# A change to a kernel

A Trainium2 kernel in Tile. Each change is traced through the code before it is run; then its result is given, and at the end why.

## The inputs

From the reference program:

~~~python
kernel_name = 'mk_hybrid_d1_jaxref_r8_52f1ac'
~~~

The reference program's inputs, by name, type and shape:

~~~text
L0_attn_a_x: float32 [1, 2048, 256]
L0_attn_a_Wq: float32 [256, 256]
L0_attn_a_bq: float32 [256]
L0_attn_a_Wk: float32 [64, 256]
L0_attn_a_bk: float32 [64]
L0_attn_a_Wv: float32 [64, 256]
L0_attn_a_bv: float32 [64]
L0_attn_a_Wo: float32 [256, 256]
L0_attn_a_bo: float32 [256]
L0_attn_b_Wq: float32 [256, 256]
L0_attn_b_Wk: float32 [256, 256]
L0_attn_b_Wv: float32 [256, 256]
L0_attn_b_Wo: float32 [256, 256]
L0_ffn_gate_W_packed: int32 [2048, 128]
L0_ffn_gate_scales: float32 [2048, 8]
L0_ffn_up_W_packed: int32 [2048, 128]
L0_ffn_up_scales: float32 [2048, 8]
L0_ffn_down_W_packed: int32 [256, 1024]
L0_ffn_down_scales: float32 [256, 64]
~~~

## The kernel

This version passes the check below. Parts that the changes do not touch are left out, as marked.

~~~python
from contextlib import ExitStack
from itertools import zip_longest
import concourse.bass as bass
import concourse.tile as tile
from concourse import mybir
from concourse._compat import with_exitstack
from concourse.masks import make_identity
F32 = mybir.dt.float32
F32R = mybir.dt.float32r
BF16 = mybir.dt.bfloat16
U8 = mybir.dt.uint8
U32 = mybir.dt.uint32
I32 = mybir.dt.int32
FP8 = mybir.dt.float8e4
AF = mybir.ActivationFunctionType
ALU = mybir.AluOpType
AX = mybir.AxisListType
PSUM = bass.MemoryType.PSUM
P = 128
S = 2048
D = 256
NH = 16
HD = 16
NKV = 4
NG = NH // 4
MLP = 2048
NFC = MLP // P
TB = 512
NB = S // TB
NT = TB // P
EPS = 1e-5
NEG = -(2.0 ** 127)
QK_SCALE = HD ** -0.5
GELU_A = 0.044715
GELU_C = 0.7978845608028654
VW = HD + 1
V_PAD = 32 - VW
def weave(main, side, rest=0):
    done = 0
    for n, step in enumerate(main):
        first, *second = step if isinstance(step, tuple) else (step,)
        first()
        want = min(len(side), -(-(n + 1) * len(side) // max(1, len(main) - rest)))
        while done < want:
            side[done]()
            done += 1
        for f in second:
            f()
    while done < len(side):
        side[done]()
        done += 1
def blend(a, b):
    keyed = [((n + 0.5) / len(a), 0, n, f) for n, f in enumerate(a)]
    keyed += [((n + 0.5) / len(b), 1, n, f) for n, f in enumerate(b)]
    return [f for *_, f in sorted(keyed, key=lambda k: k[:3])]
def cut(steps, n):
    while 0 < n < len(steps) and getattr(steps[n - 1], "open", False):
        n += 1
    return steps[:n], steps[n:]
def holding(f):
    f.open = True
    return f
# ... lines 63 to 88 left out
):
# ... lines 90 to 96 left out
    const = ctx.enter_context(tc.tile_pool(name="const", bufs=1))
    small = ctx.enter_context(tc.tile_pool(name="small", bufs=2))
    pre = ctx.enter_context(tc.tile_pool(name="pre", bufs=1))
    psum = ctx.enter_context(tc.tile_pool(name="psum", bufs=1, space=PSUM))
    dram = ctx.enter_context(tc.tile_pool(name="dram", bufs=1, space=bass.MemoryType.DRAM))
    def ps_s():
        return psum.tile([P, 2, 512], F32, tag="s", name="ps_s", bufs=3)
    def ps_av():
        return psum.tile([P, 512], F32, tag="av", name="ps_av")
    def ps_m():
        return psum.tile([P, 512], F32, tag="m", name="ps_m")
    xt = [const.tile([P, NT, D], F32, tag=f"x{b}", name=f"x{b}") for b in range(NB)]
    def load_x(b, part=slice(0, NT)):
        own = x[b * TB : (b + 1) * TB, :].rearrange("(t p) d -> p t d", p=P)
        nc.sync.dma_start(out=xt[b][:, part], in_=own[:, part])
    def load_w(parts, tag, pool, by):
        width = sum(w.shape[1] for w in parts)
        t = pool.tile([P, 2, width], F32, tag=tag, name=tag)
        at = 0
        for w in parts:
            n = w.shape[1]
            by.dma_start(
                out=t[:, :, at : at + n], in_=w.rearrange("(c p) n -> p c n", p=P)
            )
            at += n
        return t
    first_w = ctx.enter_context(ExitStack())
    once = first_w.enter_context(tc.tile_pool(name="once", bufs=1))
    cos_t = once.tile([P, S // P, HD], F32, tag="cos", name="cos_t")
    sin_t = once.tile([P, S // P, HD], F32, tag="sin", name="sin_t")
    def load_angles(part):
        for t, src in ((cos_t, rope_cos), (sin_t, rope_sin)):
            nc.sync.dma_start(
                out=t[:, part, :], in_=src.rearrange("(t p) d -> p t d", p=P)[:, part]
            )
# ... lines 132 to 134 left out
    bqkv = once.tile([P, D + 2 * 64], F32, tag="bqkv", name="bqkv")
    for src, at in ((bq, 0), (bk, D), (bv, D + 64)):
        n = src.shape[1]
        nc.sync.dma_start(out=bqkv[:, at : at + n], in_=src.broadcast_to([P, n]))
    wqkv_a = load_w([wq_a, wk_a, wv_a], "wqkv_a", once, nc.scalar)
    bo_t = once.tile([P, D], F32, tag="bo", name="bo_t")
    nc.scalar.dma_start(out=bo_t, in_=bo.broadcast_to([P, D]))
    for b in range(1, NB):
        load_x(b)
    load_angles(slice(NT, S // P))
    wo_first = load_w([wo_a], "wo", pre, nc.sync)
    wqkv_second = load_w([wq_b, wk_b, wv_b], "wqkv_b", const, nc.sync)
    neg_half = const.tile([P, NT], F32, tag="neg_half", name="neg_half")
    nc.gpsimd.memset(neg_half, -0.5)
    ident = const.tile([P, P], F32, tag="ident", name="ident")
    make_identity(nc, ident)
    ident_b = const.tile([P, P], BF16, tag="ident_b", name="ident_b")
    nc.vector.tensor_copy(ident_b, ident)
    mask_w = const.tile([P, 2, 2, P], BF16, tag="mask_w", name="mask_w")
    mask_t = const.tile([P, 2, 2, P // 2], BF16, tag="mask_t", name="mask_t")
    nothing = const.tile([P, TB], BF16, tag="nothing", name="nothing")
    nc.vector.memset(nothing, 0.0)
    sel = const.tile([P, 2, P], BF16, tag="sel", name="sel")
    m_pad = const.tile([P, NT, 2, 64], BF16, tag="m_pad", name="m_pad")
    nrot = D + 64
    w_swap = once.tile([P, 2, nrot], F32, tag="w_swap", name="w_swap")
    b_swap = once.tile([P, nrot], F32, tag="b_swap", name="b_swap")
    bias = once.tile([P, 3, 2], F32, tag="bias", name="bias")
    def swapped_columns():
        for dst, src in (
            (b_swap.unsqueeze(1), bqkv[:, :nrot].unsqueeze(1)), (w_swap, wqkv_a[:, :, :nrot])
        ):
            for to, of in ((0, 1), (1, 0)):
                nc.gpsimd.tensor_copy(
                    dst.rearrange("p c (f two) -> p c f two", two=2)[:, :, :, to],
                    src.rearrange("p c (f two) -> p c f two", two=2)[:, :, :, of],
                )
    def turned_biases():
        pt = ps_av()
        for c in range(3):
            n = min(P, nrot - c * P)
            for k, src in ((0, bqkv), (1, b_swap)):
                nc.tensor.matmul(
                    pt[:n, 2 * c + k : 2 * c + k + 1], lhsT=src[0:1, c * P : c * P + n],
                    rhs=ident[0:1, 0:1], start=True, stop=True,
                )
        nc.vector.tensor_copy(bias[:, :2], pt[:, :4].rearrange("p (c k) -> p c k", k=2))
        nc.vector.tensor_copy(bias[:64, 2], pt[:64, 4:6])
    def masks(pool):
        w_f = pool.tile([64, 2, 2, P], F32, tag="w_f", name="w_f")
        t_f = pool.tile([64, 2, 2, P // 2], F32, tag="t_f", name="t_f")
        nc.gpsimd.memset(w_f, 0.0)
        nc.gpsimd.memset(t_f, 0.0)
        def put(to, fill, compare, base, step, row=1):
            nc.gpsimd.affine_select(
                out=to, in_=to, pattern=[[step, to.shape[1]]], compare_op=compare, fill=fill,
                base=base, channel_multiplier=row,
            )
        def triangles():
            for kind, alone in ((0, 63), (1, 0)):
                for part in range(2):
                    put(t_f[:, kind, part, :], NEG, ALU.is_ge, 0, *((-1,) if kind == 0 else (1, -1)))
                part = 1 - kind
                put(t_f[:, kind, part, :], NEG, ALU.not_equal, -alone, 0)
                if kind == 0:
                    put(w_f[:, 0, 0, :64], 1.0, ALU.not_equal, 0, -1)
                    put(w_f[:, 0, 1, 64:127], 1.0, ALU.not_equal, 0, -1)
                    put(w_f[:, 0, 1, :64], 1.0, ALU.not_equal, -alone, 0)
                else:
                    put(w_f[:, 1, 1, 64:], 1.0, ALU.not_equal, 0, -1)
                    put(w_f[:, 1, 0, 1:64], 1.0, ALU.not_equal, -1, -1)
                    put(w_f[:, 1, 0, 64:], 1.0, ALU.not_equal, -alone, 0)
        def both_halves():
            for to, of in ((mask_w, w_f), (mask_t, t_f)):
                nc.vector.tensor_copy(to[:64], of)
                nc.sync.dma_start(out=to[64:], in_=to[:64])
        def picks():
            sel_f = pool.tile([P, 2, P], F32, tag="sel_f", name="sel_f")
            nc.gpsimd.memset(sel_f, 0.0)
            for p in range(2):
                for r in range(2):
                    for h in range(3):
                        nc.gpsimd.affine_select(
                            out=sel_f[:, p, :], in_=sel_f[:, p, :], pattern=[[0, P]],
                            compare_op=ALU.not_equal, fill=1.0, base=-(64 * r + 3 * p + h),
                            channel_multiplier=1,
                        )
            nc.gpsimd.tensor_copy(sel, sel_f)
            nc.gpsimd.memset(m_pad, 0.0)
        return triangles, both_halves, picks
    wg = const.tile([P, 2, MLP], F32, tag="wg", name="wg")
    wu = const.tile([P, 2, MLP], F32, tag="wu", name="wu")
    wd_kept = dram.tile([P, NFC, D], F32, tag="wd_kept", name="wd_kept")
    def layernorm_steps(xb, held):
        def one(i):
            if i == 0:
                held["sums"] = small.tile([P, NT, 6], F32, tag="stats", name="stats")
                held["mv"] = small.tile([P, NT, 2], F32, tag="mv", name="mv")
            nc.vector.bn_stats(held["sums"][:, i, :], xb[:, i, :])
            nc.vector.bn_aggr(held["mv"][:, i, :], held["sums"][:, i, :])
        def root():
            ve = small.tile([P, NT], F32, tag="ve", name="ve")
            nc.vector.tensor_scalar(ve, held["mv"][:, :, 1], EPS, None, ALU.add)
            rstd = small.tile([P, NT], F32, tag="rstd", name="rstd")
            nc.gpsimd.tensor_tensor(rstd, ve, neg_half, ALU.pow)
            held["stats"] = (held["mv"], rstd)
        return [lambda i=i: one(i) for i in range(NT)] + [root]
    def normed(xb, i, stats):
        mv, rstd = stats
        xn = small.tile([P, D], F32, tag="xn", name="xn", bufs=4)
        nc.vector.tensor_scalar(
            xn, xb[:, i, :], mv[:, i, 0:1], rstd[:, i : i + 1], ALU.subtract, ALU.mult
        )
        return xn
    def new_xnT():
        return pre.tile([P, 2, TB], F32, tag="xnT", name="xnT", bufs=2)
    def dequant_steps(pool):
        def unpack(src, scale, results, done):
# ... lines 253 to 255 left out
            def load():
                q = pool.tile([P, TB], I32, tag="dq_q", name="dq_q", bufs=2)
                nc.sync.dma_start(out=q, in_=src) if len(src.shape) == 2 else nc.sync.dma_start(
                    out=q.rearrange("p (c h) -> p c h", h=D), in_=src
                )
                s = pool.tile([P, TB], F32, tag="dq_s", name="dq_s", bufs=2)
                for r in range(8):
                    rows = s[16 * r : 16 * (r + 1), :]
                    row = scale(r)
                    if len(row.shape) == 3:
                        rows = rows.rearrange("p (c h) -> p c h", h=D)
                    nc.gpsimd.dma_start(out=rows, in_=row.broadcast_to(list(rows.shape)))
                held["q"], held["s"] = q, s
            def lowest():
                b8 = pool.tile([P, TB], U8, tag="dq_b", name="dq_b")
                nc.gpsimd.tensor_copy(
                    b8, held["q"].bitcast(U8).rearrange("p (n k) -> p n k", k=4)[:, :, 0]
                )
                held["w"] = b8.bitcast(U32)
            def move(k):
                w = held["w"]
                t = pool.tile([P, n], U32, tag=f"dq_t{k}", name="dq_t")
                v = pool.tile([P, n], U32, tag=f"dq_v{k}", name="dq_v")
# ... lines 279 to 284 left out
                e = pool.tile([P, n], U32, tag=f"dq_e{k}", name="dq_e")
                nc.vector.tensor_tensor(e, t, v, ALU.bitwise_or)
                held[k] = e
            def scaled(k):
                to = results()[k]
                code, sc = held[k].bitcast(FP8), held["s"]
                if len(to.shape) == 3:
                    code = code.rearrange("p (c h) -> p c h", h=D)
                    sc = sc.rearrange("p (c h) -> p c h", h=D)
                nc.vector.scalar_tensor_tensor(to, code, 64.0, sc, ALU.mult, ALU.mult)
                if k == 1 and done:
                    done()
# ... lines 297 to 309 left out
        for k in range(4):
            cc = slice(2 * k, 2 * k + 2)
            held = {}
            def results(held=held):
                if not held:
                    held["t"] = pool.tile([P, 4, D], F32, tag="dq_d", name="dq_d")
                w = held["t"].rearrange("p (c b) h -> p b c h", b=2)
                return w[:, 0], w[:, 1]
            def done(held=held, k=k):
                nc.sync.dma_start(out=wd_kept[:, 4 * k : 4 * k + 4, :], in_=held["t"])
# ... lines 320 to 322 left out
        steps = pieces[0][:1]
# ... lines 324 to 326 left out
    class Attention:
        def __init__(self, first, wqkv):
            self.first, self.wqkv = first, wqkv
            self.kvh = NKV if first else NH
            self.npair = NKV if first else NH // 2
            self.krows = self.kvh * HD
            self.kT, self.vv, self.qT, self.mT, self.att = {}, {}, {}, {}, {}
            self.q_d, self.k_d = {}, {}
            self.owed, self.after = [], []
        def place(self, pool, b):
            kvh = self.kvh
            self.kT[b] = pool.tile([P, self.npair, TB], F32R, tag=f"kT{b}", name=f"kT{b}")
            v_b = pool.tile([P, NT, kvh * VW + V_PAD], F32, tag=f"v{b}", name=f"v{b}")
            nc.gpsimd.memset(v_b[:, :, kvh * VW :], 0.0)
            ones = v_b[:, :, : kvh * VW].rearrange("p t (h c) -> p t h c", c=VW)
            nc.gpsimd.memset(ones[:, :, :, HD : HD + 1], 1.0)
            self.vv[b] = v_b
        def prep_steps(self, b, alone=False, load=False, picks=None, amid=(), fill=None):
            first, wqkv, krows = self.first, self.wqkv, self.krows
            xb = xt[b]
            held = {}
            def norm(i):
                held["xn", i] = normed(xb, i, held["stats"])
            def add_bias():
                for i in range(NT):
                    nc.gpsimd.tensor_tensor(xb[:, i, :], xb[:, i, :], bo_t, ALU.add)
            def turn_x(n):
# ... lines 354 to 359 left out
                else:
                    pt = ps_m()
                for c in range(2):
                    for i in range(2):
                        nc.tensor.transpose(
                            pt[:, (2 * c + i) * P : (2 * c + i + 1) * P],
                            held["xn", 2 * n + i][:, c * P : (c + 1) * P], ident,
                        )
                nc.scalar.copy(
                    held["xnT"][:, :, 2 * n * P : 2 * (n + 1) * P],
                    pt.rearrange("p (c t) -> p c t", c=2),
                )
            def copies(k):
                if k == 0:
                    held["turns"] = self.wk.tile([P, 2, TB], F32, tag="turns", name="turns", bufs=1)
                table = (cos_t, sin_t)[k][:, b * NT : (b + 1) * NT, :]
                rep = self.wk.tile([P, NT, P // HD, HD], F32, tag="rep", name="rep")
                nc.gpsimd.tensor_copy(
                    rep, table.unsqueeze(2).broadcast_to([P, NT, P // HD, HD])
                )
                held["rep", k] = rep
            def turn_angles(k):
                if k == 0 and alone:
                    held["angles"] = ps_s()
                pt = held["angles"][:, k, :] if alone else ps_m()
                for i in range(NT):
                    nc.tensor.transpose(
                        pt[:, i * P : (i + 1) * P],
                        held["rep", k][:, i].rearrange("p h d -> p (h d)"), ident,
                    )
                nc.scalar.copy(held["turns"][:, k, :], pt)
            def project(pt, w, c, n):
                for kc in range(2):
                    nc.tensor.matmul(
                        pt[:n], lhsT=w[:, kc, c * P : c * P + n], rhs=held["xnT"][:, kc, :],
                        start=(kc == 0), stop=(kc == 1),
                    )
            def room(c, swapped):
                return ps_s()[:, 0, :] if alone else ps_m()
            def straight(c, n):
                pt = room(c, 0)
                project(pt, wqkv, c, n)
                plain, r = [
                    self.wk.tile([P, TB], F32, tag=f"r{k}", name="r", bufs=1 + k) for k in range(2)
                ]
                other = self.wk.tile([P, TB], F32, tag="r2", name="r", bufs=2)
                nc.scalar.activation(plain[:n], pt[:n], AF.Identity, bias=bias[:n, c, 0:1])
                for to, of in ((0, 1), (1, 0)):
                    nc.sync.dma_start(
                        out=other[:n].rearrange("(f two) t -> two f t", two=2)[to],
                        in_=plain[:n].rearrange("(f two) t -> two f t", two=2)[of],
                    )
                nc.vector.scalar_tensor_tensor(
                    r[:n], pt[:n], bias[:n, c, 0:1], held["turns"][:n, 0, :], ALU.add, ALU.mult,
                )
                held["straight", c] = r, other
            def rotated(c, n):
                r, other = held["straight", c]
                nc.vector.tensor_tensor(other[:n], other[:n], held["turns"][:n, 1, :], ALU.mult)
                nc.gpsimd.tensor_tensor(r[:n], r[:n], other[:n], ALU.add)
                held["of", c] = r
            def of_chunk(f, c):
                def step():
                    held["of"] = held["of", c]
                    f(c, krows if c == 2 else P)
                return step
            def pair(c, n):
                pt = held["pair", c] = ps_s()
                project(pt[:, 0, :], wqkv, c, n)
                project(pt[:, 1, :], w_swap, c, n)
            def rotated_pair(c, n):
                pt = held["pair", c]
                for swapped in range(2):
                    r = self.wk.tile([P, TB], F32, tag=f"r{swapped}", name="r", bufs=1 + swapped)
                    nc.vector.scalar_tensor_tensor(
                        r[:n], pt[:n, swapped, :], bias[:n, c, swapped : swapped + 1],
                        held["turns"][:n, swapped, :], ALU.add, ALU.mult,
                    )
                    held["r", swapped] = r
                r = self.wk.tile([P, TB], F32, tag="sum", name="sum", bufs=2)
                nc.vector.tensor_tensor(
                    r[:n], held["r", 0][:n], held["r", 1][:n], ALU.add
                )
                held["of"] = r
            def plain(c, n):
                held["of"] = room(c, 0)
                project(held["of"], wqkv, c, n)
            def high(c, n):
                h = pre.tile([P, TB], F32R, tag="high", name="high", bufs=2)
                nc.scalar.copy(h[:n], held["of"][:n])
                held["high"] = h
            def low(c, n):
                to = dram.tile([2, n, TB], F32, tag=f"h{first}{b}{c}", name="h")
                h = held["high"]
                lo = pre.tile([P, TB], F32R, tag="low", name="low", bufs=2)
                nc.sync.dma_start(out=to[0], in_=h[:n].bitcast(F32))
                nc.vector.tensor_tensor(
                    lo[:n], held["of"][:n], h[:n].bitcast(F32), ALU.subtract
                )
                nc.sync.dma_start(out=to[1], in_=lo[:n].bitcast(F32))
                held["halves", c] = (h, lo)
                (self.q_d if c < 2 else self.k_d)[b, c] = to
            def choices():
                nc.gpsimd.memset(picks.bitcast(F32), 0.0)
                for half in range(2):
                    for p in range(2):
                        to = picks[:, p, half].rearrange("k (r h c d) -> k r h c d", r=2, h=2, d=HD)
                        of = ident[:, 2 * HD * p : 2 * HD * (p + 1)]
                        nc.gpsimd.tensor_copy(
                            to[:, :, half],
                            of.rearrange("k (r d) -> k r d", d=HD).unsqueeze(2).broadcast_to(
                                [P, 2, 2, HD]
                            ),
                        )
                    to = picks[:64, 2, half].rearrange("k (r c h d) -> k r c h d", r=2, h=2, d=HD)
                    nc.gpsimd.tensor_copy(
                        to[:, :, :, half],
                        ident[:64, :HD].unsqueeze(1).unsqueeze(1).broadcast_to([64, 2, 2, HD]),
                    )
            def set_keys(c, n):
                pt = ps_s()[:, 0, :]
                for half in range(2):
                    nc.tensor.matmul(
                        pt, lhsT=picks[:n, 2, half], rhs=held["halves", c][half][:n],
                        start=(half == 0), stop=(half == 1),
                    )
                nc.scalar.copy(self.kT[b][:, 0, :], pt)
            def set_queries():
                to = self.qpool.tile([P, 2, TB], F32R, tag="qT", name="qT", bufs=3)
                pt = ps_s()
                for p in range(2):
                    for half in range(2):
                        nc.tensor.matmul(
                            pt[:, p, :], lhsT=picks[:, p, half], rhs=held["halves", 0][half],
                            start=(half == 0), stop=(half == 1),
                        )
                nc.scalar.copy(to[:, 0], pt[:, 0])
                nc.vector.tensor_copy(to[:, 1], pt[:, 1])
                self.qT[b, 0] = to
            def value(n):
                if alone and (n == 0 or not first):
                    held["value"] = ps_av() if first else ps_s()[:, 0, :]
                pt = held["value"] = held["value"] if alone else ps_m()
                at = 2 * krows * n if alone and first else 0
                for i in range(2):
                    to = pt[:, at + i * krows : at + (i + 1) * krows]
                    t = (2 * n + i) * P
                    for c in range(2):
                        nc.tensor.matmul(
                            to, lhsT=held["xnT"][:, c, t : t + P],
                            rhs=wqkv[:, c, D + krows : D + 2 * krows],
                            start=(c == 0), stop=(c == 1),
                        )
            def keep_value(n):
                at = 2 * krows * n if alone and first else 0
                to = self.vv[b][:, 2 * n : 2 * n + 2, : self.kvh * VW].rearrange(
                    "p t (h c) -> p t h c", c=VW
                )[:, :, :, :HD]
                of = held["value"][:, at : at + 2 * krows].rearrange(
                    "p (t h d) -> p t h d", t=2, d=HD
                )
                if first:
                    bias_v = bqkv[:, D + krows :].rearrange("p (h d) -> p h d", d=HD)
                    for i in range(2):
                        nc.vector.tensor_tensor(to[:, i], of[:, i], bias_v, ALU.add)
                else:
                    nc.scalar.copy(to, of)
            def values():
                for n in range(2):
                    value(n)
                    keep_value(n)
            steps = layernorm_steps(xb, held)
            steps += [lambda k=k: copies(k) for k in range(2)] if first else []
            steps += [lambda i=i: norm(i) for i in range(NT)]
            steps += [add_bias] if first and not alone else []
            if first:
                steps.append(lambda: turn_angles(0))
                steps += [lambda: fill(4)] if picks else []
                steps.append(lambda: turn_angles(1))
            steps += [lambda: turn_x(0), lambda: turn_x(1)]
            steps.insert(len(steps) - 1, turned_biases) if first and alone else None
            if first and not alone:
                keep = lambda n: (value(n), keep_value(n))
                of = lambda f, c: lambda: f(c, krows if c == 2 else P)
                steps += [of(straight, 0), lambda: keep(0), of(rotated, 0), of(straight, 2)]
                steps += [of_chunk(high, 0), of_chunk(low, 0), of(rotated, 2), of(straight, 1)]
                steps += [of_chunk(high, 2), of_chunk(low, 2), of(rotated, 1), lambda: keep(1)]
                steps += [of_chunk(high, 1), of_chunk(low, 1), lambda: self.load_k(b, 2)]
                return steps
            steps += [choices] if picks else []
            if picks:
                of = lambda f, c: lambda: f(c, krows if c == 2 else P)
                steps.append(lambda: fill(3))
                steps += [of(f, c) for c in (2, 0) for f in (pair, rotated_pair, high, low)]
                steps += [of(pair, 1), lambda: set_keys(2, krows), lambda: fill(2), set_queries]
                steps.append(lambda: fill(3))
                steps += [lambda: self.load_k(b, 2, 1), lambda: self.load_q(b, 1)]
                for step, idle in zip(amid, (0, 0, 1, 1, 2, 2, 2, 0, 1)):
                    steps += [step, lambda idle=idle: fill(idle)]
                steps[-1:-1] = [lambda: value(0), lambda: value(1)]
                self.after = [lambda: keep_value(0), lambda: keep_value(1)]
                self.after += [of(f, 1) for f in (rotated_pair, high, low)]
                self.after += [lambda: self.load_q(b, 2), add_bias]
                return steps
            else:
                kc = [*range(2, (D + krows + P - 1) // P)]
                for c in [*kc, 0, 1] if alone else [0, *kc, 1]:
                    n = min(P, D + krows - c * P)
                    if c == 1 and alone:
                        steps.append(values)
                    steps.append(holding(lambda c=c, n=n: plain(c, n)))
                    steps += [holding(lambda c=c, n=n: high(c, n)), lambda c=c, n=n: low(c, n)]
                    if c >= 2:
                        steps.append(lambda c=c: self.load_k(b, c))
                    elif c == 0 and load:
                        steps += [lambda g=g: self.load_q(b, g) for g in range(2)]
            if not alone:
                for n in range(2):
                    steps.append(lambda n=n: (value(n), keep_value(n)))
            return steps
        def load_k(self, b, c, done=0):
            p0 = 4 * (c - 2)
            for r in range(2):
                for half in range(2):
                    of = self.k_d[b, c][half]
                    if self.first:
                        src = of.rearrange("(h d) t -> d h t", d=HD)
                    else:
                        src = of.rearrange("(h r d) t -> r d h t", r=2, d=HD)[r]
                    for copy in range(2):
                        row = 64 * r + 32 * copy + 16 * half
                        nc.gpsimd.dma_start(
                            out=self.kT[b][row : row + HD, p0 + done : p0 + 4, :].bitcast(F32),
                            in_=src[:, done:],
                        )
        def load_q(self, b, g):
            to = self.qpool.tile([P, 2, TB], F32R, tag="qT", name="qT", bufs=3)
            rows = slice(64 * (g % 2), 64 * (g % 2) + 64)
            for half in range(2):
                src = self.q_d[b, g // 2][half, rows].rearrange("(h r d) t -> r d h t", r=2, d=HD)
                for r in range(2):
                    for copy in range(2):
                        row = 64 * r + 32 * half + 16 * copy
                        nc.sync.dma_start(out=to[row : row + HD].bitcast(F32), in_=src[r])
            self.qT[b, g] = to
        def key_rows(self, c, g, p, r, at):
            return self.kT[c][64 * r : 64 * r + 64, g if self.first else 2 * g + p, at]
        @staticmethod
        def add_mask(pt, kind, at):
            for part in range(2):
                to = slice(at + 64 * part, at + 64 * part + 64)
                for r in range(2):
                    rows = slice(64 * r, 64 * r + 64)
                    nc.tensor.matmul(
                        pt[:, r, to], lhsT=mask_w[rows, kind, part, :],
                        rhs=mask_t[rows, kind, part, :], start=False, stop=(part == 1),
                    )
        def settle(self, kind=None):
            due = [f for k, f in self.owed if kind in (None, k)]
            if due:
                due, self.owed = self.owed, []
                for _, f in due:
                    f()
        def max_steps(self, b, g):
            held = {}
            def scores(i, c, p):
                if not held:
                    held["mx"] = self.wk.tile([P, NT, 4, NB], F32, tag="mx", name="mx")
# ... lines 628 to 630 left out
                for r in range(2):
                    nc.tensor.matmul(
                        pt[:, r, :w],
                        lhsT=self.qT[b, g][64 * r : 64 * r + 64, p, i * P : (i + 1) * P],
# ... lines 635 to 637 left out
                def masked():
                    self.add_mask(pt, 0, w - P)
                    reduced()
                def reduced():
                    nc.vector.tensor_reduce(
                        held["mx"][:, i, 2 * p : 2 * p + 2, c], pt[:, :, :w], AX.X, ALU.max
                    )
# ... lines 645 to 648 left out
            def gather():
                self.settle()
                nm = self.wk.tile([P, NT, 4], F32, tag="nm", name="nm")
# ... lines 652 to 657 left out
                less = self.wk.tile([P, NT, 2, 2], F32, tag="rest", name="rest")
# ... lines 659 to 663 left out
            def turn():
                pt = ps_m()
                for _ in range(4 if (b, g) <= (1, 0) else 0):
                    nc.tensor.matmul(
                        pt, lhsT=sel[:, 0, :], rhs=nothing, start=True, stop=True
                    )
                for i in range(NT):
                    nc.tensor.matmul(
                        pt[:, i * P : (i + 1) * P],
                        lhsT=m_pad[:, i].rearrange("p r c -> p (r c)"), rhs=ident_b,
                        start=True, stop=True,
                    )
                self.mT[b, g] = self.wk.tile([P, TB], BF16, tag="mT", name="mT")
# ... lines 677 to 680 left out
        def value_steps(self, b, g):
            nk = NT * (b + 1)
            held = {"pending": []}
            def values(half):
                self.settle()
                kt, q0, es_ = held["pending"][0]
                whole = (b, g) == (NB - 1, NG - 1)
                few = whole or TB - q0 <= TB // 2
                if half == 1:
                    held["pending"].pop(0)
                if few and half != whole:
                    return
                if kt == 0 and half == whole:
                    held["av"] = ps_av()
                own = slice(q0, TB) if few else slice(*((q0, TB // 2), (TB // 2, TB))[half])
                for j in range(4):
                    h = g if self.first else 4 * g + j
                    nc.tensor.matmul(
                        held["av"][32 * j : 32 * j + 32, own],
                        lhsT=self.vv[kt // NT][:, kt % NT, h * VW : h * VW + 32],
                        rhs=es_[j // 2][:, j % 2, own],
                        start=(kt == 0 and half == whole), stop=(kt == nk - 1),
                    )
            def pair(kt, p):
# ... lines 705 to 709 left out
                for r in range(2):
                    nc.tensor.matmul(
                        pt[:, r, q0:], lhsT=sel[64 * r : 64 * r + 64, p, :],
                        rhs=self.mT[b, g][64 * r : 64 * r + 64, q0:], start=True, stop=False,
                    )
                for r in range(2):
                    nc.tensor.matmul(
                        pt[:, r, q0:], lhsT=self.key_rows(kt // NT, g, p, r, keys),
                        rhs=self.qT[b, g][64 * r : 64 * r + 64, p, q0:],
                        start=False, stop=not diagonal,
                    )
                e = self.wk.tile([P, 2, TB], F32, tag="e", name="e", bufs=4)
                def masked():
                    self.add_mask(pt, 1, q0)
                    exponentials()
                def exponentials():
                    nc.scalar.activation(e[:, :, q0:], pt[:, :, q0:], AF.Exp, scale=QK_SCALE)
# ... lines 727 to 734 left out
            def end():
                values(0)
                values(1)
                o = pre.tile([P, TB], F32, tag="o", name="o")
                nc.scalar.copy(o, held["av"])
                held["o"] = o
            def divide():
                o = held["o"]
                pt = ps_m()
                for i in range(NT):
                    nc.tensor.transpose(
                        pt[:, i * P : (i + 1) * P], o[:, i * P : (i + 1) * P], ident
                    )
                heads = pt.rearrange("p (t j c) -> p t j c", t=NT, c=32)
                rec = small.tile([P, NT, 4], F32, tag="rec", name="rec")
                nc.vector.reciprocal(rec, heads[:, :, :, HD])
                if g == 0:
                    self.att[b] = pre.tile([P, NT, NG, 4, HD], F32, tag="att", name="att")
                nc.vector.tensor_tensor(
                    self.att[b][:, :, g], heads[:, :, :, :HD],
                    rec.unsqueeze(3).broadcast_to([P, NT, 4, HD]), ALU.mult,
                )
            steps = []
            for kt in range(nk):
                for p in range(2):
                    scored = lambda kt=kt, p=p: pair(kt, p)
                    steps.append((scored, lambda p=p: values(p)) if kt else scored)
            return steps, end, divide
        def out_steps(self, b):
            held = {}
            def turn(n):
                pt = ps_m()
                for i in range(2):
                    flat = self.att[b][:, 2 * n + i].rearrange("p g j c -> p (g j c)")
                    for c in range(2):
                        nc.tensor.transpose(
                            pt[:, (2 * i + c) * P : (2 * i + c + 1) * P],
                            flat[:, c * P : (c + 1) * P], ident,
                        )
                aT = pre.tile([P, 2, 2, P], F32, tag="aT", name="aT")
                nc.scalar.copy(aT, pt.rearrange("p (i c t) -> p i c t", i=2, c=2))
                held[n] = aT
            def project(n):
                po = ps_m()
                for i in range(2):
                    for c in range(2):
                        nc.tensor.matmul(
                            po[:, i * D : (i + 1) * D], lhsT=held[n][:, i, c, :],
                            rhs=self.wo[:, c, :], start=(c == 0), stop=(c == 1),
                        )
                to = xt[b][:, 2 * n : 2 * n + 2, :]
                nc.vector.tensor_tensor(
                    to, po.rearrange("p (i d) -> p i d", i=2), to, ALU.add
                )
            return [lambda n=n, f=f: f(n) for n in range(2) for f in (turn, project)]
        def run(self, extra, beside):
            units = [(b, g) for b in range(NB) for g in range(NG)]
            room = [0 if n < NG else 9 if n + 1 == len(units) else 2 * (g < 3 or b + 1 == NB)
                    for n, (b, g) in enumerate(units)]
            shares = [-(-len(extra) * sum(room[: n + 1]) // sum(room)) for n in range(len(units))]
            given, ending, ahead, early = 0, [], [], None
            def zeros():
                pt = ps_m()
                for _ in range(2):
                    nc.tensor.matmul(
                        pt, lhsT=sel[:, 0, :], rhs=nothing, start=True, stop=True
                    )
            for n, (b, g) in enumerate(units):
                lead, more = [], []
                if g == 0 and b > 0:
                    more += self.out_steps(b - 1)
                if g == 0 and b + 1 < NB:
                    ahead = self.prep_steps(b + 1)
                    third = len(ahead) / 3
                    few = [round(third) - (1 if b else 2), round(third) + (1 if b else 2) + 2 * self.first, len(ahead)]
                if g < 3 and b + 1 < NB:
                    part, ahead = cut(ahead, few[g])
                    more += part
                if shares[n] > given:
                    more = blend(more, extra[given : shares[n]])
                    given = shares[n]
                if n == 0 and self.after:
                    lead, more = self.after[:2], self.after[2:] + more
                elif n + 2 < len(units):
                    self.load_q(*units[n + 2])
                maxima, turn = [], None
                if n + 1 < len(units):
                    maxima, turn = early or self.max_steps(*units[n + 1])
                    early = None
                    if g == 2 and 0 < b < NB - 1:
                        others, then = self.max_steps(b + 1, 0)
                        half = len(maxima) // 2
                        maxima = maxima[:half] + blend(maxima[half:-1], others[:4]) + maxima[-1:]
                        early = others[4:], then
                else:
                    more = blend(more, beside)
                steps, end, divide = self.value_steps(b, g)
                for at, step in zip((0, 2), ending):
                    scored, *summed = steps[at] if isinstance(steps[at], tuple) else (steps[at],)
                    steps[at] = (scored, step, *summed)
                if turn:
                    scored, summed = steps[-1]
                    steps[-1] = (turn, scored, summed)
                if (b, g) == (0, 3):
                    maxima = blend(maxima[:-1], [zeros] * 8) + maxima[-1:]
                first = len(maxima) * 3 // len(steps)
                weave(steps[:3], lead + maxima[:first])
                weave(steps[3:], blend(maxima[first:], more) if maxima else more, rest=3)
                ending = [end, divide]
            end()
            return [divide] + self.out_steps(NB - 1)
    class Mlp:
        def __init__(self, last):
            self.last = last
            self.xnT = {}
        def prep_steps(self, b):
            held = {}
            def norm(i):
                held["xn", i] = normed(xt[b], i, held["stats"])
            def turn(i):
                if i == 0:
                    self.xnT[b] = new_xnT()
                xn = held["xn", i].rearrange("p (f two) -> p two f", two=2)
                pt = ps_m()
                for c in range(2):
                    nc.tensor.transpose(pt[:, c * P : (c + 1) * P], xn[:, c, :], ident)
                nc.scalar.copy(
                    self.xnT[b][:, :, i * P : (i + 1) * P],
                    pt[:, : 2 * P].rearrange("p (c t) -> p c t", c=2),
                )
            return (
                layernorm_steps(xt[b], held) + [lambda i=i: norm(i) for i in range(NT)]
                + [lambda i=i: turn(i) for i in range(NT)]
            )
        def run(self, sides, downs):
            with tc.tile_pool(name="ff", bufs=2, reuse_waits="tile") as ff:
                wd = ff.tile([P, NFC, D], F32, tag="wd", name="wd", bufs=1)
                nc.sync.dma_start(out=wd, in_=wd_kept)
                for b in range(NB):
                    inter = ff.tile([P, NFC, TB], F32, tag="inter", name="inter", bufs=1)
                    def features(fc, b=b, inter=inter):
                        pt = ps_s()
                        for k, w in ((0, wg), (1, wu)):
                            for c in range(2):
                                nc.tensor.matmul(
                                    pt[:, k, :], lhsT=w[:, c, fc * P : (fc + 1) * P],
                                    rhs=self.xnT[b][:, c, :], start=(c == 0), stop=(c == 1),
                                )
                        gate, up = pt[:, 0, :], pt[:, 1, :]
                        t = ff.tile([P, TB], F32, tag="t", name="t", bufs=3)
# ... lines 885 to 895 left out
                    def down(i, part, b=b, inter=inter, held={}):
                        if part == 0:
                            held["po"] = ps_m() if i % 2 else ps_av()
                        po = held["po"]
                        for fc in range(4 * part, 4 * part + 4):
                            nc.tensor.matmul(
                                po[:, :D], lhsT=inter[:, fc, i * P : (i + 1) * P],
                                rhs=wd[:, fc, :], start=(fc == 0), stop=(fc == NFC - 1),
# ... lines 904 to 917 left out
    at = Attention(True, wqkv_a)
    with tc.tile_pool(name="wk1", bufs=2) as wk, tc.tile_pool(name="kv1", bufs=1) as kv:
        at.wk = at.qpool = wk
        with tc.tile_pool(name="init", bufs=1) as pool:
            zeros = pool.tile([P, TB], BF16, tag="zeros", name="zeros")
# ... lines 923 to 925 left out
            at.place(kv, 0)
            idle = ps_m()
            def fill(n):
                for _ in range(n):
                    nc.tensor.matmul(idle, lhsT=zeros[:, :P], rhs=zeros, start=True, stop=True)
            fill(22)
            spread = pool.tile([P, 3, 2, P], F32R, tag="spread", name="spread")
# ... lines 933 to 945 left out
        with tc.tile_pool(name="dq", bufs=1, reuse_waits="tile") as pool:
            left = at.run(dequant_steps(pool), mlps[0].prep_steps(0))
    first_w.close()
    at = Attention(False, wqkv_second)
    with tc.tile_pool(name="kv20", bufs=1, reuse_waits="tile") as kv0, tc.tile_pool(
        name="wk2", bufs=2, reuse_waits="tile"
    ) as wk:
        at.qpool, at.wk = kv0, wk
        def place():
            at.place(kv0, 0)
            at.wo = load_w([wo_b], "wo", pre, nc.sync)
        steps, turn = at.max_steps(0, 0)
# ... lines 958 to 961 left out
        with tc.tile_pool(name="kv2", bufs=1, reuse_waits="tile") as kv:
# ... lines 963 to 966 left out
def kernel(**inputs):
# ... lines 968 to 970 left out
    def weight(name):
        return np.ascontiguousarray(np.asarray(inputs[name]).T)
    def row(name):
        return np.ascontiguousarray(inputs[name]).reshape(1, -1)
    def features(name):
        a = np.asarray(inputs[name]).T
        a = a.reshape(a.shape[0], MLP // 256, P, 2).transpose(0, 1, 3, 2)
        return np.ascontiguousarray(a).reshape(-1, MLP)
    inv_freq = np.float32(1.0) / np.float32(10000.0) ** (
        np.arange(0, HD, 2, dtype=np.float32) / np.float32(HD)
    )
    freqs = np.arange(S, dtype=np.float32)[:, None] * inv_freq[None, :]
    cos = np.repeat(np.cos(freqs), 2, axis=1)
    sin = np.stack((-np.sin(freqs), np.sin(freqs)), axis=-1).reshape(S, HD)
    a, b, f = "L0_attn_a_", "L0_attn_b_", "L0_ffn_"
    arrays = {
# ... lines 987 to 999 left out
    args = [
        nc.dram_tensor(name, v.shape, mybir.dt.from_np(v.dtype), kind="ExternalInput").ap()
        for name, v in arrays.items()
    ]
    args.append(nc.dram_tensor("out", (S, D), F32, kind="ExternalOutput").ap())
# ... lines 1005 to 1009 left out
~~~

## The check

Each version is built for the chip and then run in the instruction-level simulator with its race detector on. The run must end, and the outputs must be finite and agree with the reference within bounds. A version can fail by a data race, a semaphore race, a deadlock, NaN or inf, wrong values, a read of memory that it has not written, or a refusal by the build. The simulator fills memory that was never written with NaN and refuses most reads of bytes that still belong to an earlier tile. Tile gives a tile its slot at its first write; tiles of one tag take their slots in the order in which the code first writes them, while other ready work may be reordered; a deadlock over slots is found when the kernel is built.

## Change 1, to the kernel above

~~~diff
--- before.py
+++ after.py
@@ -172,14 +172,15 @@
     def turned_biases():
         pt = ps_av()
         for c in range(3):
-            n = min(P, nrot - c * P)
             for k, src in ((0, bqkv), (1, b_swap)):
+                n = min(P, nrot - c * P) if k else P
                 nc.tensor.matmul(
                     pt[:n, 2 * c + k : 2 * c + k + 1], lhsT=src[0:1, c * P : c * P + n],
                     rhs=ident[0:1, 0:1], start=True, stop=True,
                 )
         nc.vector.tensor_copy(bias[:, :2], pt[:, :4].rearrange("p (c k) -> p c k", k=2))
-        nc.vector.tensor_copy(bias[:64, 2], pt[:64, 4:6])
+        nc.vector.tensor_copy(bias[:, 2, 0:1], pt[:, 4:5])
+        nc.vector.tensor_copy(bias[:64, 2, 1:2], pt[:64, 5:6])
     def masks(pool):
         w_f = pool.tile([64, 2, 2, P], F32, tag="w_f", name="w_f")
         t_f = pool.tile([64, 2, 2, P // 2], F32, tag="t_f", name="t_f")
@@ -398,12 +399,12 @@
                 return ps_s()[:, 0, :] if alone else ps_m()
             def straight(c, n):
                 pt = room(c, 0)
-                project(pt, wqkv, c, n)
+                project(pt, wqkv, c, P)
                 plain, r = [
                     self.wk.tile([P, TB], F32, tag=f"r{k}", name="r", bufs=1 + k) for k in range(2)
                 ]
                 other = self.wk.tile([P, TB], F32, tag="r2", name="r", bufs=2)
-                nc.scalar.activation(plain[:n], pt[:n], AF.Identity, bias=bias[:n, c, 0:1])
+                nc.scalar.activation(plain, pt, AF.Identity, bias=bias[:, c, 0:1])
                 for to, of in ((0, 1), (1, 0)):
                     nc.sync.dma_start(
                         out=other[:n].rearrange("(f two) t -> two f t", two=2)[to],
@@ -413,6 +414,21 @@
                     r[:n], pt[:n], bias[:n, c, 0:1], held["turns"][:n, 0, :], ALU.add, ALU.mult,
                 )
                 held["straight", c] = r, other
+                if c == 2:
+                    held["values"] = plain
+            def turn_values():
+                pt = ps_m()
+                for i in range(NT):
+                    nc.tensor.transpose(
+                        pt[:, i * krows : (i + 1) * krows],
+                        held["values"][krows:, i * P : (i + 1) * P], ident[krows:, krows:],
+                    )
+                nc.vector.tensor_copy(
+                    self.vv[b][:, :, : self.kvh * VW].rearrange(
+                        "p t (h c) -> p t h c", c=VW
+                    )[:, :, :, :HD],
+                    pt[:, : NT * krows].rearrange("p (t h d) -> p t h d", t=NT, d=HD),
+                )
             def rotated(c, n):
                 r, other = held["straight", c]
                 nc.vector.tensor_tensor(other[:n], other[:n], held["turns"][:n, 1, :], ALU.mult)
@@ -541,10 +557,10 @@
             if first and not alone:
                 keep = lambda n: (value(n), keep_value(n))
                 of = lambda f, c: lambda: f(c, krows if c == 2 else P)
-                steps += [of(straight, 0), lambda: keep(0), of(rotated, 0), of(straight, 2)]
-                steps += [of_chunk(high, 0), of_chunk(low, 0), of(rotated, 2), of(straight, 1)]
-                steps += [of_chunk(high, 2), of_chunk(low, 2), of(rotated, 1), lambda: keep(1)]
-                steps += [of_chunk(high, 1), of_chunk(low, 1), lambda: self.load_k(b, 2)]
+                steps += [of(straight, 2), turn_values, of(straight, 0), of(rotated, 2)]
+                steps += [of(rotated, 0), of_chunk(high, 2), of_chunk(low, 2), of(straight, 1)]
+                steps += [of_chunk(high, 0), of_chunk(low, 0), of(rotated, 1)]
+                steps += [lambda: self.load_k(b, 2), of_chunk(high, 1), of_chunk(low, 1)]
                 return steps
             steps += [choices] if picks else []
             if picks:
@@ -806,7 +822,7 @@
                 if g == 0 and b + 1 < NB:
                     ahead = self.prep_steps(b + 1)
                     third = len(ahead) / 3
-                    few = [round(third) - (1 if b else 2), round(third) + (1 if b else 2) + 2 * self.first, len(ahead)]
+                    few = [round(third) - (1 if b else 2) + self.first, round(third) + (1 if b else 2) + 5 * self.first, len(ahead)]
                 if g < 3 and b + 1 < NB:
                     part, ahead = cut(ahead, few[g])
                     more += part
~~~

### Trace

1. The hunks in order.
 - `turned_biases`: for `k == 0`, `n` becomes 128 in every chunk. `bias[:, 2]` column 0 is copied over 128 rows and column 1 over 64. It touches one `av` bank and `bias`.
 - `straight`: it projects 128 columns for every chunk and writes the whole of `plain` (tag `r0`). For `c == 2` it stores `held["values"]`.
 - `turn_values`: new. It makes four transposes from `plain` rows 64 to 127 into an `m` bank, then a Vector copy into `self.vv[b]`.
 - Step list: the order is new, both `keep` steps go, and `load_k` comes earlier.
 - `few`: the cut counts change when `self.first` is true.

2. `turned_biases`. Here `nrot` = 320.
 - For `k = 0`, `src[0:1, c*128 : c*128+128]` ends at 384 for c = 2, and `bqkv` is `D + 2 * 64` = 384 wide. The three loads at 0, 256 and 320 fill it.
 - For `k = 1`, n is 128, 128, 64, so `b_swap` stays within 320.
 - The new copy reads `pt[:, 4:5]`, written on 128 rows. `pt[:64, 5:6]` was written on 64 rows.
 - Each matmul has `start=True` on its own column. The Trainium skill says such a start clears bits over the bank and leaves other data alone, so earlier columns survive.
 - `bias[64:, 2, 0]` now holds columns 320 to 383, which are `bv`. `bias[64:, 2, 1]` is never written; `rotated_pair` reads `bias[:n, c, ...]` with n = 64 for c = 2, so it is never read.

3. `straight` widths. For c = 2, `w[:, kc, 256:384]` lies inside `wqkv_a`, whose width is 256+64+64 = 384. Rows 0 to 63 of `pt` are keys and rows 64 to 127 values.
 - `nc.scalar.activation(plain, pt, ..., bias=bias[:, c, 0:1])` reads 128 written PSUM rows and 128 written bias rows.
 - The exchange DMAs and the `scalar_tensor_tensor` still use `[:n]` = 64 rows. Rows above 63 of `r` and `other` stay unread, since `rotated`, `high` and `low` use `[:n]`.
 - `pt` has two readers, both inside `straight`, so the single `m` slot is released before the next step takes it.

4. Is the transpose legal and correct? The input `held["values"][64:, i*128 : ...]` is [64, 128] and the identity `ident[64:, 64:]` is [64, 64]; both start at partition 64.
 - The output is `pt[:, i*64 : (i+1)*64]`, [128, 64], from PSUM partition 0. All are F32, as an fp32 transpose into PSUM needs.
 - `ident[64+j, 64+k]` is one exactly for j = k, so output column j is value column j.
 - Four outputs fill columns 0 to 255 of one bank.
 - The Trainium skill warns about TensorE writes from different row tiles into one bank. All four use rows 64 to 127. The previous full-row writer was `project`, whose ACT and Vector readers must finish before this `m` tile gets its slot. The next `project` waits for the Vector copy. No mixed row tiles meet in that bank.

5. Layout of the copy. Destination `self.vv[b][:, :, :68]` viewed as (t, h, 17) and cut to 16 gives [128, 4, 4, 16]. The source is 256 columns as (t=4, h=4, d=16).
 - For i = 0, h = 0, d = 0 the column is 0; for i = 3, h = 3, d = 15 it is 3*64+63 = 255. This matches the transposes.
 - Three free dimensions on Vector, PSUM in and SBUF out: the shape of operand that `divide` also uses.
 - The bias `bv` came in with the activation, so dropping `bias_v` loses nothing. The ones column at offset 16 and the padding are untouched. Four token tiles are covered, as the two `keep` calls covered them.

6. Does `plain` outlive its slot? Tag `r0` has one buffer. The order is `straight(2)`, `turn_values`, `straight(0)`. The transposes are written before the next `r0` tile's first write, so that activation waits for them and for the two DMAs. The transposes need only `plain` and the `m` slot, neither of which depends on `straight(0)`. No cycle arises.

7. Tags `r1` and `r2`, two buffers each. Tiles in order: chunk 2, chunk 0, chunk 1.
 - The third `r1` tile is written in `straight(1)`, needing chunk 2's `r` to be finished. Its last users `rotated(2)`, `high(2)`, `low(2)` all stand before `straight(1)`.
 - The third `r2` tile needs `rotated(2)`, also earlier.
 - In the next block, `straight(2)` reuses chunk 0's slot, finished at `low(0)`.
 - `high` and `low` pairs stay adjacent; each `of_chunk` resets `held["of"]` first, so `held["high"]` belongs to the same chunk.

8. Do the cuts still satisfy `load_q`? At unit (b, 2), `self.load_q(*units[n + 2])` asks for (b+1, 0) while the list is built, so `q_d[b+1, 0]` must have been set in units (b, 0) and (b, 1).
 - Common steps: 5 layernorm, 2 copies, 4 norms, `add_bias`, 2 angle turns, 2 `turn_x` = 16.
 - The new tail is 4+4+3+3 = 14, total 30, `third` = 10.
 - b = 0: `few` is 10-2+1 = 9 and 10+2+5 = 17, sum 26. b = 1, 2: 10-1+1 = 10 and 10+1+5 = 16, sum 26.
 - Tail step 10 is `low` of chunk 0: straight2, turn_values, straight0, rotated2, rotated0, high2, low2, straight1, high0, low0. So step 26 is exactly `low(0)`. None of these steps is `open`, so `cut` does not shift.
 - The old list had 31 steps and cuts of 9+13 or 8+14 = 22, ending also on `low(0)`; the counts agree with the passing code.

9. Later deadlines. Unit (b, 2) gets four steps: rotated1, `load_k`, high1, low1.
 - `load_k(b, 2)` reads `k_d[b, 2]`, set by `low(2)` at step 23.
 - The early `max_steps(b + 1, 0)` places four score steps in the second half of unit (b, 2). Their order lies partly in left-out lines, but `load_k` moved from last of nine remaining steps to second of four, thus no later against them.
 - `load_q(b+1, 2)` is called in unit (b+1, 0), after `low(1)`. `load_q(b+1, 1)` uses `q_d[b+1, 0]`.
 - `turn_values` is step 18, in unit (b, 1), where `keep(0)` stood; `vv[b+1]` is first read by values in unit (b+1, 0).

10. Second attention. `self.first` is False, so `few` adds 0 and its branch is the old expression. `straight` and `turn_values` are built only into the `first and not alone` list. `self.first` is an attribute, distinct from the local `first` that `run` assigns.

11. Weighing. No fault was found. The riskiest new access is the transpose out of `plain` rows 64 to 127, held in a one-buffer tag; it is closed by `of(straight, 2), turn_values, of(straight, 0)`, with `bias[:, 2, 0:1]` supplying all rows. The tightest count, 26 steps ending on `low(0)`, closes exactly. The remaining doubt is a builder rule on fp32 transposes starting at partition 64. The forecast is a pass.

Verdict before the run: it passes the check (chance of passing: 89 in 100).

### Result

The version passed the check.

## Why change 1 passed

A near version deadlocked:

~~~text
DeadlockException: Deadlock detected!
Tile r_979 (needed by I-984, InstTensorScalarPtr from kernel.py::413) is waiting for a slot of tag 'r1' of pool 'wk1' (bufs=2); all of that tag's slots are held by r_933, r_952.
Tile ps_m_1038 (needed by I-1039, InstMatmult from kernel.py::683) is waiting for a slot of tag 'm' of pool 'psum' (bufs=1); all of that tag's slots are held by ps_m_975.
If the tiles on a line above must be live at the same time, raise bufs= for their tag or give some of them another tag.
  line 1021, in kernel: with tile.TileContext(nc) as tc:
~~~

From that version to this one:

~~~diff
--- before.py
+++ after.py
@@ -559,7 +559,7 @@
                 of = lambda f, c: lambda: f(c, krows if c == 2 else P)
                 steps += [of(straight, 2), turn_values, of(straight, 0), of(rotated, 2)]
-                steps += [of(rotated, 0), of(straight, 1), of_chunk(high, 0), of_chunk(low, 0)]
-                steps += [of_chunk(high, 2), of_chunk(low, 2), of(rotated, 1), lambda: self.load_k(b, 2)]
-                steps += [of_chunk(high, 1), of_chunk(low, 1)]
+                steps += [of(rotated, 0), of_chunk(high, 2), of_chunk(low, 2), of(straight, 1)]
+                steps += [of_chunk(high, 0), of_chunk(low, 0), of(rotated, 1)]
+                steps += [lambda: self.load_k(b, 2), of_chunk(high, 1), of_chunk(low, 1)]
                 return steps
             steps += [choices] if picks else []
@@ -823,5 +823,5 @@
                     ahead = self.prep_steps(b + 1)
                     third = len(ahead) / 3
-                    few = [round(third) - (1 if b else 2), round(third) + (1 if b else 2) + 4 * self.first, len(ahead)]
+                    few = [round(third) - (1 if b else 2) + self.first, round(third) + (1 if b else 2) + 5 * self.first, len(ahead)]
                 if g < 3 and b + 1 < NB:
                     part, ahead = cut(ahead, few[g])
~~~

The step list was the easiest place to break. Tag `r1` has two buffers (`bufs=1 + k`), and each of the three `straight` calls in a block writes one `r1` tile. That tile is read until its chunk's `low`, so the third write, in `straight(1)`, needs an earlier chunk finished. This version writes `of(rotated, 0), of_chunk(high, 2), of_chunk(low, 2), of(straight, 1)`: chunk 2's tile has its last reader before the third is wanted.

The near version wrote `of(straight, 1)` before both `high`/`low` pairs. Its message shows this: `r_979`, needed by I-984 (the `scalar_tensor_tensor` in `straight`), waits on `r1`, held by `r_933` and `r_952`, likely the tiles of chunks 2 and 0. `ps_m_975` is likely that `straight`'s bank, which cannot be freed before I-984 reads it. So I-1039, likely the first matmul of `turn`, waits for tag `m` (`bufs=1`).

The rule comes from the message: a tile waits while all its tag's slots are held. Why the later `low` steps were not issued first is not printed; they likely stood behind I-984. The near version was refused at the build, so nothing of it ran in the simulator.

On a chip. No chip run of this version is shown, and a pass in the simulator leaves that open.

The trace in hindsight. The forecast was right. Step 7 decided it: it counted two `r1` buffers against three tiles and closed the risk with `rotated(2)`, `high(2)`, `low(2)` before `straight(1)`, the very order the near version lacked. Recounted: 16 + 14 = 30 steps; cuts 10 + 16 and 9 + 17 both give 26, the place of `low(0)`; the old list, 31 steps, cut at 22, also on `low(0)`.

Step 11 ranked the transpose from `plain` as riskiest, while the near failure came from the order in step 7. Step 9 rested partly on left-out lines, as it said. The result settles, for this checker, the doubt over fp32 transposes starting at partition 64.

To carry over. When reordering steps that each write a tile of a tag with fewer buffers than tiles, check that the last reader of an earlier tile is written before the first write that needs its slot. Check too which single-buffer PSUM tile that blocked write would keep held.
